# A change to a kernel

A Trainium2 kernel in raw Bass. Each change is traced through the code before it is run; then its result is given, and at the end why.

## The inputs

From the reference program:

~~~python
kernel_name = 'mk_seq_preln_d1_jaxref_r4_3ef11b'
_drawn_inputs = setup_inputs
def setup_inputs(seed: int=0):
    np.random.seed(seed)
    _w = jnp.asarray
    def _L0_attn_setup():
        import jax, jax.numpy as jnp
        import numpy as np
        HIDDEN = 1024
        NUM_HEADS = 32
        HEAD_DIM = HIDDEN // NUM_HEADS
        B, S = (2, 256)
        def _alibi_slopes(n):
            start = 2.0 ** (-2.0 ** (-(np.log2(n) - 3)))
            return np.array([start ** (i + 1) for i in range(n)], dtype=np.float32)
        key = jax.random.key(seed)
        k1, k2, k3, k4 = jax.random.split(key, 4)
        hidden_states = jax.random.normal(k1, (B, S, HIDDEN), jnp.float32)
        Wq = jax.random.normal(k2, (HIDDEN, HIDDEN), jnp.float32) * 0.02
        Wkv = jax.random.normal(k3, (HIDDEN, 2 * HEAD_DIM), jnp.float32) * 0.02
        Wo = jax.random.normal(k4, (HIDDEN, HIDDEN), jnp.float32) * 0.02
        return {'hidden_states': hidden_states, 'Wq': Wq, 'Wkv': Wkv, 'Wo': Wo}
    _L0_attn_in = _L0_attn_setup()
    def _L0_ffn_setup():
        import jax, jax.numpy as jnp
        import numpy as np
        IN_FEATURES = 1024
        def _dequantize(qweight, scale, zero_point):
            N, K_packed = qweight.shape
            groups = K_packed // 3
            p = qweight.reshape(N, groups, 3)
            v0 = p[:, :, 0] & 63
            v1 = p[:, :, 0] >> 6 & 63
            v2 = p[:, :, 1] & 63
            v3 = p[:, :, 2] & 63
            unpacked = jnp.stack([v0, v1, v2, v3], axis=2).reshape(N, groups * 4)
            unpacked = unpacked[:, :IN_FEATURES]
            return (unpacked.astype(jnp.float32) - zero_point) * scale
        key = jax.random.key(seed)
        k1, k2, k3, k4, k5 = jax.random.split(key, 5)
        x = jax.random.normal(k1, (8, 512, 1024), dtype=jnp.float32)
        qweight = jax.random.randint(k2, (1024, 768), 0, 1024, dtype=jnp.int32)
        weight_scale = jax.random.uniform(k3, (1024, 1), dtype=jnp.float32) * 0.02 + 0.001
        weight_zero_point = jax.random.uniform(k4, (1024, 1), dtype=jnp.float32) * 63.0
        bias = jax.random.normal(k5, (1024,), dtype=jnp.float32)
        return {'x': x, 'qweight': qweight, 'weight_scale': weight_scale, 'weight_zero_point': weight_zero_point, 'bias': bias}
    _L0_ffn_in = _L0_ffn_setup()
    _d = {'L0_attn_hidden_states': _L0_attn_in['hidden_states'], 'L0_attn_Wq': _L0_attn_in['Wq'], 'L0_attn_Wkv': _L0_attn_in['Wkv'], 'L0_attn_Wo': _L0_attn_in['Wo'], 'L0_ffn_qweight': _L0_ffn_in['qweight'], 'L0_ffn_weight_scale': _L0_ffn_in['weight_scale'], 'L0_ffn_weight_zero_point': _L0_ffn_in['weight_zero_point'], 'L0_ffn_bias': _L0_ffn_in['bias']}
    _x0 = _d['L0_attn_hidden_states']
    _d['L0_attn_hidden_states'] = jax.random.normal(jax.random.fold_in(jax.random.key(seed), 1), (4, 512, 1024), dtype=_x0.dtype)
    del _x0
    return _d
def setup_inputs(seed=0):
    import zlib
    import numpy as np
    out = dict(_drawn_inputs(seed))
    spreads = {}
    factors = {}
    for name, (base, spread) in spreads.items():
        noise = np.random.default_rng([zlib.crc32(name.encode()), seed]).standard_normal(out[name].shape)
        drawn = base * np.exp(spread * noise) if base else spread * noise
        out[name] = jnp.asarray(drawn.astype(out[name].dtype))
    for name, factor in factors.items():
        out[name] = (out[name] * factor).astype(out[name].dtype)
    return out
~~~

## The kernel

This version passes the check below. Parts that the changes do not touch are left out, as marked.

~~~python
from contextlib import ExitStack
import concourse.bass as bass
import numpy as np
from concourse import mybir
ALU = mybir.AluOpType
ACT = mybir.ActivationFunctionType
F32 = mybir.dt.float32
F32R = mybir.dt.float32r
BF16 = mybir.dt.bfloat16
I32 = mybir.dt.int32
P = 128
B, S, D = 4, 512, 1024
HEADS, HD = 32, 32
ROWS = B * S
CK = D // P
# ... lines 16 to 22 left out
R_BIAS, R_MAX, R_END = 96, 98, 100
KB_LEN = tuple(S - P * kb for kb in range(4))
PT_COLS = sum(KB_LEN)
# ... lines 26 to 28 left out
UNITS = tuple((kb, j, 1) for kb in (0, 1) for j in range(4)) + ((2, 0, 2), (2, 2, 2), (3, 0, 4))
# ... lines 30 to 37 left out
def at_least(eng, sem, value):
    if value <= 0:
        return
    eng.wait_ge(sem, value)
def layer(nc, x, x_t, wq, wkv, wo, qweight_t, rows, kpos, slopes, out_t, qh_d, ql_d, ext_d, wi_d, inv_d, o_d, st_d):
    ctx = ExitStack()
    with ctx:
        def sem(name):
            return ctx.enter_context(nc.semaphore(name))
        def tensors(stack, side="left"):
            def sb(name, shape, dt=F32):
                return stack.enter_context(nc.sbuf_tensor(name, shape, dt, side=side))
# ... lines 50 to 57 left out
        kst = sb("kst", [P, ROWS], F32R)
# ... lines 59 to 65 left out
        with ExitStack() as stage:
            sb = tensors(stage)
            xt0 = sb("xt0", [P, 2 * CK, S], F32R)
            qst = [xt0[:, 4 * i:4 * i + 4, :] for i in range(4)]
# ... lines 70 to 81 left out
            mean_b, rstd_b = sb("mean_b", [P, S]), sb("rstd_b", [P, 2, S])
            kt = sb("kt", [P, S])
            qt = sb("qt", [P, 2, S])
            qh, ql = sb("qh", [P, 2, S], F32R), sb("ql", [P, 2, S], F32R)
            qw, qi = sb("qw", [P, D], I32), sb("qi", [P, D], I32)
            ssq = sb("ssq", [P, 4])
            turned_st = sb("turned_st", [2 * TPB, P])
            wt = sb("wt", [P, D], F32R)
        with ExitStack() as stage:
            sb = tensors(stage)
            sb("place_of_q", [P, 2 * CK, S])
            pt = [sb(f"pt{i}", [P, 4, PT_ROW]) for i in range(2)]
            o_st = sb("o_st", [P, S])
        sb = tensors(ctx, "right")
        sb("to_512_bytes", [P, 40])
        woh, wol = sb("woh", [P, CK, D], F32R), sb("wol", [P, CK, D], F32R)
        o_a = sb("o_a", [P, CK, 2, S], F32R)
        ob, inv_b = sb("ob", [P, 4, S]), sb("inv_b", [P, 2, S])
        pr = sb("pr", [P, 2, S], F32R)
        acc = sb("acc", [P, S])
        ysn = sb("ysn", [P, S])
        outer.close()
        sb = tensors(ctx)
        x2 = [None, sb("x2_odd", [P, CK, S])]
        share_r = sb("share_r", [P, P], F32R)
        scal = sb("scal", [P, 3 * CK])
        zs = sb("zs", [P, CK])
        dev = sb("dev", [P, S])
        sb("unused", [P, 224])
        x2[0] = sb("x2_even", [P, CK, S])
        with ExitStack() as early:
            inv_1 = tensors(early)("inv_1", [P, CK, S])
        yh = sb("yh", [P, CK, S], F32R)
        with ExitStack() as early:
            o_b = tensors(early)("o_b", [P, CK, 2, S], F32R)
        wi = sb("wi", [P, CK, CK, P], F32R)
        yl = sb("yl", [P, CK, S], F32R)
        xc = sb("xc", [P, 3, S])
        p_s = ctx.enter_context(nc.psum_tensor("p_s", [P, 3, S], F32))
        p_st = ctx.enter_context(nc.psum_tensor("p_st", [P, 3, S], F32))
        p_o2 = ctx.enter_context(nc.psum_tensor("p_o2", [P, 2, S], F32))
        p_o, p_sum = p_o2[:, 0, :], p_o2[:, 1, :]
        p_q = (p_o, p_sum, p_s[:, 0, :], p_s[:, 1, :], p_s[:, 2, :])
        p_kv = p_st[:, 0, :]
        p_vt = p_st[:, 1, :].rearrange("p (i q) -> p i q", i=TPB)
        p_mean = p_st[:, 2, :]
        ring = [p_s[:, 0, :], p_s[:, 1, :], p_s[:, 2, :], p_st[:, 0, :], p_st[:, 1, :]]
        p_mean2, p_ysum, p_var = p_o, p_sum, p_st[:, 2, :]
        consts = sem("consts")
        xs_in = [sem(f"xs_in{c}") for c in range(CK)]
        x_in = [sem(f"x_in{i}") for i in range(3)]
        x_apart = [sem(f"x_apart{i}") for i in range(2)]
        kpos_in, ext_out = sem("kpos_in"), sem("ext_out")
        raw_in = [sem(f"raw_in{c}") for c in range(CK)]
        pair_done = sem("pair_done")
        kv_in, kv_hi, kv_lo, kv_low, kv_sum = (sem(n) for n in ("kv_in", "kv_hi", "kv_lo", "kv_low", "kv_sum"))
        wq_hi, wq_lo = sem("wq_hi"), sem("wq_lo")
        ln_stats, ln_aggr, ln_std, ln_rstd = (sem(n) for n in ("ln_stats", "ln_aggr", "ln_std", "ln_rstd"))
        st_out, mean_in, mean_done = sem("st_out"), sem("mean_in"), sem("mean_done")
        neg_mean, sq_done, st_turned, st_taken = (sem(n) for n in ("neg_mean", "sq_done", "st_turned", "st_taken"))
        rstd_in = sem("rstd_in")
        x_mid, x_hi, x_lo = sem("x_mid"), sem("x_hi"), sem("x_lo")
        kv_done, kt_done, k_done, vt_done, vst_done = (sem(n) for n in ("kv_done", "kt_done", "k_done", "vt_done", "vst_done"))
# ... lines 145 to 151 stand in the diff
        mx_clear = sem("mx_clear")
        s_done, max_done, mt_done, mh_done, ml_done = (sem(n) for n in ("s_done", "max_done", "mt_done", "mh_done", "ml_done"))
        st_done, exp_done, cut_done, add_done = sem("st_done"), sem("exp_done"), sem("cut_done"), sem("add_done")
        v_done, pv_done, o_taken, sums_taken, inv_done = (
            sem(n) for n in ("v_done", "pv_done", "o_taken", "sums_taken", "inv_done"))
        o_out, inv_out = sem("o_out"), sem("inv_out")
        wo_in = [sem(f"wo_in{i}") for i in range(4)]
        wo_hi, wo_lo = sem("wo_hi"), sem("wo_lo")
        rows_in, zs_done, share_done = sem("rows_in"), sem("zs_done"), sem("share_done")
        wi_in, wi_freed = [sem(f"wi_in{m}") for m in range(CK)], sem("wi_freed")
        x2_in = [[sem(f"x2_in{i}{h}") for h in range(2)] for i in range(2)]
        o_in = [sem(f"o_in{i}") for i in range(4)]
        inv_in = [sem(f"inv_in{i}") for i in range(2)]
        inv_1_in = [sem(f"inv_1_in{i}") for i in range(6)]
        o_norm, o_hi, o_lo = (sem(n) for n in ("o_norm", "o_hi", "o_lo"))
        tile_done, evicted = sem("tile_done"), sem("evicted")
        acc_done, pr_hi, pr_lo, summed = (sem(n) for n in ("acc_done", "pr_hi", "pr_lo", "summed"))
        centred, y_hi, y_lo, squared, sq_added = (sem(n) for n in ("centred", "y_hi", "y_lo", "squared", "sq_added"))
        ys_raw, dev_done, rstd_done, ysn_done = (sem(n) for n in ("ys_raw", "dev_done", "rstd_done", "ysn_done"))
        offset_done, pre_done, res_done = sem("offset_done"), sem("pre_done"), sem("res_done")
        stored = [[sem(f"stored{i}{h}") for h in range(2)] for i in range(2)]
        LASTB = B - 1
        BY_ACT = (6, 7, 4, 5) + tuple(range(2 * TPB, TILES))
        IN_ORDER = tuple(range(TPB)) + BY_ACT
        APART = {6: qi[:, :].bitcast(F32), 7: qw[:, :].bitcast(F32)}
        CENTRE = {4: (0, 1), 5: (2, 3), 6: (4, 5), 7: (6, 7)}
        TURN_M = (2, 3, 3)
        UNPACK = {2: 0, 6: 1}
        EARLY = {3: (4, 0, 4), 4: (0, 4, 8), 5: (0, 12, 8), 6: (0, 20, 8), 7: (0, 28, 4)}
        TURN_IN = ((5, 3), (4, 0), (4, 0))
        x_rows = x.rearrange("b s d -> (b s) d")
        xt_v = x_t.rearrange("b c p q -> b p c q")
        qw_v = qweight_t.rearrange("(a p j) n -> a j p n", a=2, j=3)
        st_v = st_d.rearrange("b (i p) -> b i p", p=P)
        wi_v = wi_d.rearrange("m p e n -> p m e n")
        pair = (qt[:, 0, :], qt[:, 1, :], mean_b[:, :], rstd_b[:, 0, :])
        LATER = {5: (8,), 6: (9,), 7: (10,)}
        WQ_ORDER = [u for c in range(CK) for u in (c,) + LATER.get(c, ())] + [11, 12, 13, 14, 15]
        PHASES = (("o", 0), ("o", 1), ("f", 0), ("o", 2), ("f", 1), ("o", 3), ("f", 2), ("f", 3))
        MEAN, YSUM, SQUARES = range(3)
        SPILL_AT = (0, P, 3 * P, 6 * P)
        BANK, BANK_AT = (0, 0, 1, 2), (0, P, 0, 0)
        BANK_LAST = (1, 1, 2, 3)
        def xt(b, low):
            return (xt0 if b % 2 == 0 else xt1)[:, CK * low:CK * low + CK, :]
        def x_tile(T):
            return APART[T] if T in APART else xin[:, T % 3, :]
        def x_landed(T):
            if T in APART:
                return x_apart[T % 2], 16
            return x_in[T % 3], 16 * sum(i % 3 == T % 3 and i not in APART for i in range(T + 1))
        def bank(n):
            return n % 5 if n <= CK * LASTB else (n - CK * LASTB - 1) % 2
        def bank_before(n):
            return max((i for i in range(n) if bank(i) == bank(n)), default=-1)
        def qw_loads(e):
            return sum(i % 4 != 1 for i in range(e + 1))
        def scores_of(n):
            qb = n % 4
            return p_s[:, BANK[qb], BANK_AT[qb]:BANK_AT[qb] + (qb + 1) * P]
        def place(k):
            return k if k < TURN_AT else k + 1
        def turned_stats(b):
            return (p_st[:, 1, :] if b == 0 else p_mean)[0:2 * TPB, 0:P]
        def turned_max(s):
            return p_st[:, (TURN_AT if s > 0 else 2) % 3, 0:P]
# ... lines 218 to 251 left out
        def _(sp):
# ... lines 253 to 260 left out
                elif T not in APART:
                    at_least(sp, ln_stats, 2 * before + 2)
                sp.dma_start(x_tile(T), x_rows[T * P:(T + 1) * P, :]).then_inc(x_landed(T)[0], 16)
            def load_xs(b, c):
                at_least(sp, x_lo, CK * (b - 1) + c + 1)
                sp.dma_start(xs[:, c, :], x_t[b, c]).then_inc(xs_in[c], 16)
            def store_stats(b):
                sp.wait_ge(st_taken, b + 1)
                sp.dma_start(st_v[b], turned_st[:, :]).then_inc(st_out, 16)
            def spread_stats(b):
                sp.wait_ge(st_out, 16 * (b + 1))
                if b > 0:
                    sp.wait_ge(mean_done, 1)
                    at_least(sp, x_mid, CK * b if b > 1 else 0)
                    sp.dma_start(mean_b[:, :], st_d[b:b + 1, 0:S].to_broadcast([P, S])).then_inc(mean_in, 16)
                at_least(sp, q_freed, CK * (b - 1))
                at_least(sp, kt_done, 4 * (b - 1))
                sp.dma_start(rstd_b[:, b % 2, :], st_d[b:b + 1, S:2 * S].to_broadcast([P, S])).then_inc(rstd_in, 16)
            def load_codes(e):
                if e % 4 != 1:
                    at_least(sp, unpacked, e)
                    sp.wait_ge(sq_done, BY_ACT.index(7) + 1)
                    sp.dma_start(qw[:, :], qw_v[e // 4, max(e % 4 - 1, 0)]).then_inc(qw_in, 16)
            def project(b):
                more = b < LASTB
                if more:
                    if b > 0:
                        load_x(4 * b + 7)
                        for c in range(CK):
                            load_xs(b + 1, c)
                    load_codes(2 * b)
                else:
                    load_codes(2 * b)
                    sp.wait_ge(q_done, CK * LASTB)
                    load_q(0)
                for m in range(CK):
                    if not more and m in (6, 7):
                        store_max(m - 6)
                    if not more and m in (2, 4, 6):
                        load_q(m // 2)
                    n = CK * b + m
                    sp.wait_ge(qh_done, n + 1)
                    sp.dma_start(qh_d[b, m], qh[:, m % 2, :].bitcast(F32)).then_inc(q_out[m % 2], 16)
                    sp.wait_ge(ql_done, n + 1)
                    sp.dma_start(ql_d[b, m], ql[:, m % 2, :].bitcast(F32)).then_inc(q_out[m % 2], 16)
                    if more and m == TURN_M[b] - 1:
                        store_stats(b + 1)
                    if more and m == TURN_M[b]:
                        spread_stats(b + 1)
                    if b < LASTB - 1 and m == 4:
                        for T in range(3):
                            load_x(4 * b + 8 + T)
                    if m in UNPACK:
                        e = 2 * b + UNPACK[m]
                        sp.wait_ge(wt_done, e + 1)
                        sp.dma_start(wi_v[:, :, e, :], wt[:, :].bitcast(F32).rearrange("p (m n) -> p m n", m=CK)).then_inc(wt_out, 16)
                        if UNPACK[m] == 0:
                            load_codes(e + 1)
            def load_q(s):
                b, g = s // GROUPS, s % GROUPS
                if g == 0 or s < 3:
                    for i in range(2):
# ... lines 323 to 328 stand in the diff
                sp.dma_start(qst[s % 4][R_BIAS:R_MAX, :, :].bitcast(F32),
                             ext_d[:, 4 * S * g:4 * S * (g + 1)].rearrange("r (j q) -> r j q", j=4)).then_inc(q_in[s % 4], 16)
            def store_max(s):
                sp.wait_ge(ml_done, s + 1)
                for r, src in enumerate((mh, ml)):
                    sp.dma_start(qst[s % 4][R_MAX + r:R_MAX + r + 1, :, :].bitcast(F32).rearrange("a j (t q) -> a (j t) q", t=4),
                                 src[:, s % 2, :].bitcast(F32)).then_inc(m_in[s % 2], 16)
            def store_o(s):
                b, g = s // GROUPS, s % GROUPS
                sp.wait_ge(o_taken, s + 1)
                sp.dma_start(o_d[b, g], o_st[:, :]).then_inc(o_out, 16)
            def load_wo(h):
                at_least(sp, wo_lo, h - 3)
                sp.dma_start(wo_half(ob, h), wo[h // 2, h % 2]).then_inc(wo_in[h % 4], 16)
            def attend(s):
                if 0 < s and s + 3 < STEPS:
                    at_least(sp, st_done, NU * s)
                    load_q(s + 3)
                if 0 < s < STEPS - 1:
                    store_max(s + 1)
                if s == 1:
                    sp.wait_ge(ql_done, CK * B)
                    for i in range(2):
                        sp.wait_ge(q_out[i], 32 * (B * CK // 2))
                    sp.wait_ge(wt_out, 16 * 2 * B)
                if 1 <= s <= HALVES:
                    load_wo(s - 1)
                for k in range(CK):
                    if k < 7 and s == (17 + k if k < 2 else 17 + 2 * k):
                        load_inv(k)
                    if s == (19 + 2 * k if k < 4 else 14 + 2 * k):
                        load_o(k)
                if s == STEPS - 2:
                    load_inv(7)
                    load_x2(0, 0)
                    load_x2(0, 1)
                if s == STEPS - 1:
                    for k in range(CK, CK + 4):
                        load_inv(k)
                        load_o(k)
                    load_inv(CK + 4)
                    load_inv(CK + 5)
                if s > 0:
                    store_o(s - 1)
                b = s // GROUPS - 1
                if s % GROUPS == 6 and b >= 0:
                    sp.wait_ge(inv_done, 16 * b + 16)
                    sp.dma_start(inv_d[b, :, :], sums[:, :]).then_inc(inv_out, 16)
            def load_x2(t, half):
                at_least(sp, stored[t % 2][half], 64 * (t // 2))
                if t == 0:
                    sp.wait_ge(st_done, NU * (STEPS - 2))
                if t == 1:
                    sp.wait_ge(pv_done, STEPS)
                    sp.wait_ge(max_done, 4 * HEADS_ALL)
                of = slice(4 * half, 4 * half + 4)
                sp.dma_start(x2[t % 2][:, of, :], xt_v[t][:, of, :]).then_inc(x2_in[t % 2][half], 16)
            def load_o(k):
                b, g = k // CK, k % CK
                if k < 4:
                    sp.wait_ge(wo_lo, HALVES)
                sp.wait_ge(o_out, 16 * k + 16)
# ... lines 391 to 397 left out
            def load_inv(k):
                b, g = k // CK, k % CK
                sp.wait_ge(inv_out, 16 * (b + 1))
                if own_place(k) is not None:
                    sp.wait_ge(st_done, NU * (STEPS - 1 if own_place(k) < 4 else STEPS))
# ... lines 403 to 494 left out
        def _(pool):
            def cut(s, kb):
                pool.wait_ge(exp_done, NU * s + UNITS_TO[kb])
                own = pt[s % 2][:, :, PT_AT[kb]:PT_AT[kb] + P]
                pool.affine_select(out=own, in_=own, compare_op=ALU.is_ge, fill=0.0, base=0, pattern=[[0, 4], [1, P]],
                                   channel_multiplier=-1).then_inc(cut_done, 1)
            def add(s, part):
                p = pt[s % 2]
                if part == 0:
                    pool.wait_ge(cut_done, 4 * s + 2)
                    pool.tensor_tensor(p[:, :, ADD_AT:ADD_AT + 3 * P], p[:, :, PT_AT[0] + P:PT_AT[0] + S],
                                       p[:, :, PT_AT[1]:PT_AT[1] + 3 * P], ALU.add).then_inc(add_done, 1)
                else:
                    pool.wait_ge(add_done, 2 * s + 1)
                    pool.wait_ge(cut_done, 4 * s + 3)
                    to = p[:, :, ADD_AT + P:ADD_AT + 3 * P]
                    pool.tensor_tensor(to, to, p[:, :, PT_AT[2]:PT_AT[2] + 2 * P], ALU.add).then_inc(add_done, 1)
            def o_normal(k):
                pool.wait_ge(o_in[k % 4], 16 * (k // 4) + 16)
                pool.wait_ge(*inv_landed(k))
                pool.tensor_tensor(ob[:, k % 4, :], ob[:, k % 4, :], inv_at(k), ALU.mult).then_inc(o_norm, 1)
            def o_low(k):
                pool.wait_ge(o_hi, k + 1)
                pool.tensor_tensor(o_part(k, 1), ob[:, k % 4, :], o_part(k, 0), ALU.subtract).then_inc(o_lo, 1)
            def add_x2(t, m):
                pool.wait_ge(evicted, tile_at("o", t, m) + 1)
                to = acc[:, :]
                if m == 1:
                    at_least(pool, pr_lo, 3 * (t - 1) + YSUM + 1 if t > 0 else 0)
                else:
                    pool.wait_ge(acc_done, 7 * t + m - 1)
                pool.tensor_tensor(to, x2_part(t, 0) if m == 1 else to, x2_part(t, m), ALU.add).then_inc(acc_done, 1)
            def add_square(t, m):
                k = CK * t + m
                pool.wait_ge(squared, k + 1)
                to = squares_of(t)
                if m > 1:
                    pool.wait_ge(sq_added, 7 * t + m - 1)
                elif t < LASTB:
                    at_least(pool, pre_done, CK * t)
                else:
                    pool.wait_ge(o_lo, CK * B)
                pool.tensor_tensor(to, xc_at(t, 0) if m == 1 else to, xc_at(t, m), ALU.add).then_inc(sq_added, 1)
            def y_low(m):
                k = CK * LASTB + m
                pool.wait_ge(y_hi, k + 1)
                pool.tensor_tensor(y_part(LASTB, m, 1), xc_at(LASTB, m), y_part(LASTB, m, 0), ALU.subtract).then_inc(y_lo, 1)
            def add_offset(t, m):
                pool.wait_ge(offset_done, m + 1)
                pool.tensor_tensor(x2_part(t, m), x2_part(t, m), xc[:, m % 3, :], ALU.add).then_inc(pre_done, 1)
            pool.memset(ident[:, :], 0.0).then_inc(consts, 1)
            pool.memset(share[:, :], 1.0 / D).then_inc(consts, 1)
            pool.memset(pick[:, :], 1.0).then_inc(consts, 1)
            pool.memset(mask[:, :], ABOVE).then_inc(consts, 1)
            pool.memset(eps[:, :], EPS).then_inc(consts, 1)
            pool.wait_ge(consts, 5)
            pool.affine_select(out=ident[:, :], in_=ident[:, :], compare_op=ALU.not_equal, fill=1.0, base=0,
                               pattern=[[-1, P]], channel_multiplier=1).then_inc(consts, 1)
            own = mask[:, S - P:S]
            pool.affine_select(out=own, in_=own, compare_op=ALU.is_ge, fill=LOWEST, base=0,
                               pattern=[[-1, P]], channel_multiplier=1).then_inc(consts, 1)
            for at in (0, 8):
                pool.memset(pick[:, at:at + 7], 0.0).then_inc(consts, 1)
            pool.memset(mr[:, 0, 0:TPB], 0.0).then_inc(consts, 1)
            for m in mx:
                pool.memset(m[:, :], 0.0).then_inc(mx_clear, 1)
# ... lines 561 to 566 stand in the diff
                add(s, 0)
                cut(s, 2)
                cut(s, 3)
                add(s, 1)
            for m in range(1, CK):
                add_x2(0, m)
            for t in (1, 2, 3):
                for m in range(CK):
                    if m > 0:
                        add_x2(t, m)
                    for i in (2 * m, 2 * m + 1):
                        if 0 < i < CK:
                            add_square(t - 1, i)
                    if t == 1 and m > 4:
                        o_normal(2 * CK + m - 5)
                        o_low(2 * CK + m - 5)
                    if t == 2 and m > 3:
                        o_normal(3 * CK + m - 4)
                if t == 1:
                    for k in range(2 * CK + 3, 3 * CK):
                        o_normal(k)
                        o_low(k)
                if t == 2:
                    for k in range(3 * CK, 3 * CK + 4):
                        o_low(k)
                    for k in range(3 * CK + 4, 4 * CK):
                        o_normal(k)
                        o_low(k)
            for m in range(CK):
                y_low(m)
                if m in (2, 4, 6):
                    add_square(LASTB, m // 2)
            for m in range(4, CK):
                add_square(LASTB, m)
            for m in range(CK):
                add_offset(LASTB, m)
        @block.tensor
        def _(pe):
            def mean():
                pe.wait_ge(consts, 9)
                pe.wait_ge(mx_clear, 2)
                for _ in range(6):
                    pe.matmul(p_mean[:, 0:P], share[:, :], mx[0][:, :], start=True, stop=True)
                for i in range(4):
                    pe.wait_ge(pair_done, i + 1)
                    last = pe.matmul(p_mean, share[:, :], pair[i], start=(i == 0), stop=(i == 3))
                last.then_inc(mean_done, 1)
            def turn_stats(b):
                pe.wait_ge(ln_rstd, TPB * (b + 1))
                at_least(pe, neg_mean, TPB * b)
                if b == 0:
                    pe.wait_ge(consts, 10)
                else:
                    pe.wait_ge(st_taken, b)
                if b == 1:
                    pe.wait_ge(x_mid, CK)
                pe.transpose(turned_stats(b), mr[:, b % 2, :], ident[:, :]).then_inc(st_turned, 1)
            def keys_values(b, c, low):
                if not low:
                    if c == 0:
                        pe.wait_ge(kv_lo, 1)
                        at_least(pe, kv_sum, b)
# ... lines 629 to 636 left out
            def queries(b, m, c, what):
# ... lines 638 to 645 left out
                else:
                    last = pe.matmul(dst, wh, xt(b, 1)[:, c, :], start=False, stop=(c == CK - 1))
                    if c == CK - 1:
                        last.then_inc(q_done, 1)
# ... lines 650 to 662 left out
                    else:
                        pe.wait_ge(x_hi, 1)
                    for what in range(2):
                        for m in range(together):
                            queries(b, m, c, what)
                        if (b, c, what) == (0, 0, 0):
                            keys_values(b, c, False)
                    keys_values(b, c, True)
                    for m in range(together):
                        queries(b, m, c, 2)
                    if b == 0 and c == 5:
                        turn_stats(0)
                for m in range(together, CK):
                    for c in range(CK):
                        for what in range(3):
                            queries(b, m, c, what)
                        if b == LASTB and m in EARLY and 0 <= c - EARLY[m][0] < EARLY[m][2]:
                            score(EARLY[m][1] + c - EARLY[m][0])
                        if b == LASTB and (m, c) == (6, 0):
                            turn_max(0)
                        if b == LASTB and (m, c) == (7, 5):
                            turn_max(1)
                        if b < LASTB and (m, c) == TURN_IN[b]:
                            turn_stats(b + 1)
                    if m == (7 if b == 0 else 4):
                        turn_v(b)
            def score(n):
                s, j, qb = n // 16, n // 4 % 4, n % 4
                b = s // GROUPS
                if n == 0:
                    pe.wait_ge(mx_clear, 2)
                    pe.wait_ge(q_freed, CK * LASTB + 1)
                    pe.wait_ge(kst_ext, B)
                    pe.wait_ge(k_done, 2)
                if n % 16 == 0:
                    pe.wait_ge(q_in[s % 4], 64 * (s // 4) + 64)
                if qb != 1:
                    at_least(pe, max_done, n - qb - 4 + BANK_LAST[qb] + 1)
                keys = (qb + 1) * P
                pe.matmul(scores_of(n), qst[s % 4][0:R_MAX, j, qb * P:(qb + 1) * P],
                          kst[0:R_MAX, b * S:b * S + keys], start=True, stop=True).then_inc(s_done, 1)
            def free_bank(s, at):
                before = RING * s + at - 3
                if before % RING == TURN_AT:
                    at_least(pe, ml_done, min(before // RING + 2, STEPS))
                elif before >= 0:
                    k = before % RING
                    pe.wait_ge(exp_done, NU * (before // RING) + (k if k < TURN_AT else k - 1) + 1)
            def turn_max(s):
                pe.wait_ge(max_done, 16 * s + 16)
                if s > 1:
                    free_bank(s - 1, TURN_AT)
                elif s == 1:
                    pe.wait_ge(ml_done, 1)
                pe.transpose(turned_max(s), mx[s % 2][:, :], ident[:, :]).then_inc(mt_done, 1)
            def score_t(s, k):
                kb, j, heads = UNITS[k]
                b = s // GROUPS
                if k == 0:
                    pe.wait_ge(m_in[s % 2], 32 * (s // 2) + 32)
                if s == 0 and k == 0:
                    pe.wait_ge(k_done, 2 * B)
# ... lines 725 to 732 stand in the diff
                    at_least(pe, o_taken, s)
                    if s == 0:
                        pe.wait_ge(q_freed, CK * B)
                pe.wait_ge(cut_done, 4 * s + kb + 1)
                for h in range(4):
                    last = pe.matmul(p_o[32 * h:32 * h + 32, kb * P:S], vst[:, TPB * b + kb, :],
                                     pt[s % 2][:, h, PT_AT[kb]:PT_AT[kb] + KB_LEN[kb]], start=(kb == 0), stop=(kb == 3),
                                     tile_position=(0, 32 * h), skip_group_check=True)
                if kb == 3:
                    last.then_inc(v_done, 1)
            def totals(s, part):
                b, g = s // GROUPS, s % GROUPS
                if part == 0:
                    at_least(pe, sums_taken, 2 * b if g == 0 else 0)
                    pe.wait_ge(add_done, 2 * s + 2)
                at, to = ((ADD_AT, slice(0, S)), (PT_AT[3], slice(2 * P, 3 * P)))[part]
                for h in range(4):
                    last = pe.matmul(p_sum[32 * h:32 * h + 32, to], pick[:, 7 - g:39 - g],
                                     pt[s % 2][:, h, at:at + to.stop - to.start], start=(g == 0 and part == 0),
                                     stop=(g == GROUPS - 1 and part == 1), tile_position=(0, 32 * h), skip_group_check=True)
                if part == 1:
                    last.then_inc(pv_done, 1)
            ORDER = "xuxuxTGxuxuxuxuGuxuxxuuxGxu"
            GROUP = (((0,), ()), ((1, 2, 3), ()), ((), (0, 1)))
            FIRST_AT = {(STEPS - 2, 6): 0, (STEPS - 2, 10): 1, (STEPS - 1, 3): 2, (STEPS - 1, 6): 3, (STEPS - 1, 9): 4}
            def attend(s):
                n, units, groups = 4 * (4 * s + AHEAD), 0, 0
                for what in ORDER:
                    if what == "u":
                        score_t(s, units)
                        units += 1
                        if (s, units) in FIRST_AT:
                            first_tiles(FIRST_AT[s, units])
                    elif what == "x":
                        for _ in range(2 if n % 4 == 0 else 1):
                            if n < 4 * HEADS_ALL:
                                score(n)
                            n += 1
                    elif what == "T":
                        if 0 < s < STEPS - 1:
                            turn_max(s + 1)
                    else:
                        kbs, parts = GROUP[groups]
                        groups += 1
                        for kb in kbs if s > 0 else ():
                            values(s - 1, kb)
                        for part in parts if s > 0 else ():
                            totals(s - 1, part)
            def free_bank_of(u):
                at_least(pe, evicted, u - 4)
                if u == 0:
                    pe.wait_ge(max_done, 4 * HEADS_ALL)
                    pe.wait_ge(wo_lo, HALVES)
                if u in (3, 4):
                    pe.wait_ge(exp_done, NU * STEPS)
            def out_part(t, m, c):
                u = tile_at("o", t, m)
                if c == 0:
                    free_bank_of(u)
                if m == 0:
                    pe.wait_ge(o_lo, CK * t + c + 1)
                cols = slice(m * P, (m + 1) * P)
# ... lines 795 to 875 left out
        def _(act):
# ... lines 877 to 901 left out
            def x_high(b, c):
                act.wait_ge(x_mid, CK * b + c + 1)
                if c == 0:
                    at_least(act, q_done, CK * (b - 1))
# ... lines 906 to 957 left out
            def exponentials(s, k):
                kb, j, heads = UNITS[k]
                u = NU * s + k
                act.wait_ge(st_done, u + 1)
                if k == 0:
                    at_least(act, pv_done, s - 1)
                    if s == 0:
                        act.wait_ge(q_done, CK * B)
                act.activation(pt[s % 2][:, j:j + heads, PT_AT[kb]:PT_AT[kb] + KB_LEN[kb]],
                               p_st[:, place(k) % 3, 0:heads * KB_LEN[kb]].rearrange("p (j q) -> p j q", j=heads),
# ... lines 968 to 1056 left out
            act.dma_start(kt[R_BIAS:R_END, :], kpos).then_inc(kpos_in, 16)
# ... lines 1058 to 1108 left out
        def _(dve):
# ... lines 1110 to 1147 left out
            def keys_values(b):
# ... lines 1149 to 1152 left out
                dve.wait_ge(kst_ext, B)
# ... lines 1154 to 1161 left out
                dve.tensor_copy(kst[0:96, cols], kt[0:96, :]).then_inc(k_done, 1)
                dve.wait_ge(k_done, 2 * b + 1)
                dve.tensor_tensor(kst[64:96, cols], kt[64:96, :], kst[64:96, cols], ALU.subtract).then_inc(k_done, 1)
            def scaled_q(n):
                b, m = n // CK, n % CK
                dve.wait_ge(q_done, n + 1)
# ... lines 1168 to 1298 left out
                dve.wait_ge(y_hi, k + 1)
                dve.tensor_tensor(y_part(t, m, 1), xc_at(t, m), y_part(t, m, 0), ALU.subtract).then_inc(y_lo, 1)
            def sum_centred(t):
                dve.scalar_tensor_tensor(out=acc[:, :], in0=p_mean2, scalar=-float(CK), in1=acc[:, :],
                                         op0=ALU.mult, op1=ALU.add).then_inc(ys_raw, 1)
            def chain(t, i):
                centre2(t, 2 * i)
                centre2(t, 2 * i + 1)
                if i == 0:
                    sum_centred(t)
                if i == 1:
                    pair_low(t, YSUM)
                if t < LASTB:
                    y_low(t, 2 * i)
                    y_low(t, 2 * i + 1)
            def rstd2(t, half):
                dve.wait_ge(dev_done, t + 1)
                of = slice(half * S // 2, (half + 1) * S // 2)
                dve.reciprocal(dev[:, of], dev[:, of]).then_inc(rstd_done, 1)
            def sum_normal(t):
                dve.wait_ge(rstd_done, 2 * t + 2)
                dve.wait_ge(summed, 3 * t + YSUM + 1)
                if t == LASTB:
                    dve.wait_ge(pre_done, CK * t)
                dve.tensor_tensor(ysn[:, :], p_ysum, dev[:, :], ALU.mult).then_inc(ysn_done, 1)
            def offset(t, m):
                dve.wait_ge(ysn_done, t + 1)
                dve.scalar_tensor_tensor(out=x2_part(t, m), in0=ysn[:, :], scalar=zs[:, m:m + 1], in1=x2_part(t, m),
                                         op0=ALU.mult, op1=ALU.add).then_inc(pre_done, 1)
            def evict_f(t, m):
                u, k = tile_at("f", t, m), CK * t + m
                dve.wait_ge(rstd_done, 2 * t + 2)
                at_least(dve, res_done, k - 1)
                if t == 2 and m < 2:
                    dve.wait_ge(o_lo, CK * B)
                dve.wait_ge(tile_done, u + 1)
                dve.scalar_tensor_tensor(out=scaled_at(t, m), in0=ring[u % 5], scalar=scal[:, m:m + 1], in1=dev[:, :],
                                         op0=ALU.mult, op1=ALU.mult).then_inc(evicted, 1)
            def result(t, m):
                dve.wait_ge(pre_done, CK * t + m + 1)
                dve.wait_ge(evicted, tile_at("f", t, m) + 1)
                dve.scalar_tensor_tensor(out=x2_part(t, m), in0=scaled_at(t, m), scalar=scal[:, 2 * CK + m:2 * CK + m + 1],
                                         in1=x2_part(t, m), op0=ALU.add, op1=ALU.add).then_inc(res_done, 1)
            for i in range(4):
                for c in (2 * i, 2 * i + 1):
                    dve.wait_ge(xs_in[c], 16)
                dve.tensor_tensor(pair[i], xs[:, 2 * i, :], xs[:, 2 * i + 1, :], ALU.add).then_inc(pair_done, 1)
            dve.wait_ge(mean_done, 1)
            dve.tensor_tensor(xt(0, 0)[:, 0, :], xs[:, 0, :], p_mean, ALU.subtract).then_inc(x_hi, 1)
            centre(0, 0)
            for c in range(CK):
                wq_low(c)
                x_low(0, c)
                if c + 1 < CK:
                    centre(0, c + 1)
                if c in (2, 3, 4, 5):
                    rstd(c - 2)
                if c in (1, 2, 3, 4):
                    moments(c - 1)
                for u in LATER.get(c, ()):
                    wq_low(u)
            for u in range(11, 2 * CK):
# ... lines 1361 to 1366 stand in the diff
                project(b)
            for s in range(STEPS):
                attend(s)
            for m in range(3):
                evict_o(0, m)
            o_normal(CK + 6)
            o_normal(CK + 7)
            for m in range(3, CK):
                for k in (CK + 2 * m - 6, CK + 2 * m - 5):
                    if k < 2 * CK:
                        o_low(k)
                evict_o(0, m)
                if m < CK - 1:
                    for part in range(4):
                        invert(LASTB, 4 * (m - 3) + part)
            pair_low(0, MEAN)
            for t in (1, 2, 3):
                for m in range(CK):
                    evict_o(t, m)
                    if m < 4:
                        chain(t - 1, m)
                    if m == 5:
                        pair_low(t - 1, SQUARES)
                    if m == 6:
                        rstd2(t - 1, 0)
                        rstd2(t - 1, 1)
                if t == 1:
                    dve.wait_ge(rows_in, 16)
                    dve.scalar_tensor_tensor(out=zs[:, :], in0=scal[:, CK:2 * CK], scalar=-1.0, in1=scal[:, 0:CK],
                                             op0=ALU.mult, op1=ALU.mult).then_inc(zs_done, 1)
                    dve.wait_ge(zs_done, 1)
                sum_normal(t - 1)
                offset(t - 1, 0)
                pair_low(t, MEAN)
                offset(t - 1, 1)
                for m in range(CK):
                    evict_f(t - 1, m)
                    result(t - 1, m)
                    if t == LASTB and m < 4:
                        chain(t, m)
                    if (t, m) == (LASTB, 7):
                        pair_low(LASTB, SQUARES)
                    if m + 2 < CK:
                        offset(t - 1, m + 2)
            rstd2(LASTB, 0)
            rstd2(LASTB, 1)
            sum_normal(LASTB)
            for m in range(CK):
                evict_f(LASTB, m)
                result(LASTB, m)
def build(nc, x, x_t, wq, wkv, wo, qweight_t, rows, kpos, slopes, out_t):
    qh_d = nc.dram_tensor("qh_d", [B, CK, P, S], F32, kind="Internal").ap()
    ql_d = nc.dram_tensor("ql_d", [B, CK, P, S], F32, kind="Internal").ap()
    ext_d = nc.dram_tensor("ext_d", [2, HEADS * S], F32, kind="Internal").ap()
    wi_d = nc.dram_tensor("wi_d", [CK, P, CK, P], F32, kind="Internal").ap()
    inv_d = nc.dram_tensor("inv_d", [B, P, S], F32, kind="Internal").ap()
    o_d = nc.dram_tensor("o_d", [B, CK, P, S], F32, kind="Internal").ap()
    st_d = nc.dram_tensor("st_d", [B, 2 * S], F32, kind="Internal").ap()
    layer(nc, x, x_t, wq, wkv, wo, qweight_t, rows, kpos, slopes, out_t, qh_d, ql_d, ext_d, wi_d, inv_d, o_d, st_d)
def feature_order():
    return np.array([S * (c // 4) + 4 * p + c % 4 for c in range(CK) for p in range(P)])
def slope_table():
# ... lines 1429 to 1434 left out
    one = np.ones(S, dtype=np.float32)
# ... lines 1436 to 1462 left out
~~~

## The check

Each version is built for the chip and then run in the instruction-level simulator with its race detector on. The run must end, and the outputs must be finite and agree with the reference within bounds. A version can fail by a data race, a semaphore race, a deadlock, NaN or inf, wrong values, a read of memory that it has not written, or a refusal by the build. The simulator fills memory that was never written with NaN and refuses most reads of bytes that still belong to an earlier tile. The race detector takes semaphore waits and drains, with what follows from them, as order. Queue order serves between TensorE's matmuls and transposes, except in the row-tile case below; on another engine it does not order a compute instruction's write after an earlier compute instruction's read, whatever the distance. It also counts as data races, when nothing orders them, two engines on one PSUM bank and 32-partition quadrant, reads included; two matmuls from different row tiles of one tiling mode into one bank and quadrant; and two Pool instructions in which different Q7 cores both read or both write the same 16 partitions, the cores being counted from each operand's start partition. A wait on an engine's compute instruction covers its earlier compute instructions. Most reads of SBUF or PSUM bytes last written under another tensor's name are refused, padding included.

## Change 1, to the kernel above

~~~diff
--- before.py
+++ after.py
@@ -145,7 +145,7 @@
         q_done, q_freed, qh_done, ql_done = sem("q_done"), sem("q_freed"), sem("qh_done"), sem("ql_done")
         q_out = [sem(f"q_out{i}") for i in range(2)]
         qw_in, unpacked, wt_done, wt_out = (sem(n) for n in ("qw_in", "unpacked", "wt_done", "wt_out"))
-        kst_ext = sem("kst_ext")
+        kst_ext, kst_clear, q_clear = sem("kst_ext"), sem("kst_clear"), sem("q_clear")
         table_in = sem("table_in")
         q_in = [sem(f"q_in{i}") for i in range(4)]
         m_in = [sem(f"m_in{i}") for i in range(2)]
@@ -323,6 +323,8 @@
                         sp.wait_ge(q_out[i], 32 * (b + 1) * CK // 2)
                 if s == 0:
                     sp.wait_ge(ext_out, 16)
+                if s < 4:
+                    sp.wait_ge(q_clear, s + 1)
                 for r, src in enumerate((qh_d, ql_d, qh_d)):
                     sp.dma_start(qst[s % 4][32 * r:32 * r + 32, :, :].bitcast(F32),
                                  src[b, g].rearrange("(j d) q -> d j q", j=4)).then_inc(q_in[s % 4], 16)
@@ -561,6 +563,14 @@
             pool.wait_ge(kv_in, 16)
             pool.wait_ge(kv_hi, 1)
             pool.tensor_tensor(wkv2[:, :, 64:P], raw_kv[:, :, :], wkv2[:, :, 0:64], ALU.subtract).then_inc(kv_lo, 1)
+            pool.wait_ge(kv_lo, 1)
+            pool.memset(kst[96:P, :].bitcast(F32), 0.0).then_inc(kst_clear, 1)
+            pool.wait_ge(q_done, CK * LASTB)
+            pool.wait_ge(kst_clear, 1)
+            for i in range(4):
+                at_least(pool, q_clear, i)
+                pool.memset(qst[i][96:P, :, :].bitcast(F32), 0.0).then_inc(q_clear, 1)
+            pool.wait_ge(q_clear, 4)
             for s in range(STEPS):
                 cut(s, 0)
                 cut(s, 1)
@@ -725,8 +735,8 @@
                 if s == 0 and k == 1:
                     pe.wait_ge(vst_done, B)
                 free_bank(s, place(k))
-                pe.matmul(p_st[:, place(k) % 3, 0:heads * KB_LEN[kb]], kst[0:R_END, b * S + kb * P:b * S + (kb + 1) * P],
-                          qst[s % 4][0:R_END, j:j + heads, kb * P:S], start=True, stop=True).then_inc(st_done, 1)
+                pe.matmul(p_st[:, place(k) % 3, 0:heads * KB_LEN[kb]], kst[:, b * S + kb * P:b * S + (kb + 1) * P],
+                          qst[s % 4][:, j:j + heads, kb * P:S], start=True, stop=True).then_inc(st_done, 1)
             def values(s, kb):
                 b = s // GROUPS
                 if kb == 0:
@@ -1361,6 +1371,7 @@
                 wq_low(u)
             rstd(6)
             dve.wait_ge(kpos_in, 16)
+            dve.wait_ge(kst_clear, 1)
             for i in range(B):
                 dve.tensor_copy(kst[R_BIAS:R_END, i * S:(i + 1) * S], kt[R_BIAS:R_END, :]).then_inc(kst_ext, 1)
             for b in range(B):
~~~

### Trace

1. The diff, hunk by hunk.
 - Semaphores: `kst_clear` and `q_clear` are added beside `kst_ext`.
 - SP `load_q`: for s < 4, a wait `q_clear >= s + 1` before the row DMAs into `qst[s % 4]`.
 - Pool: a wait on `kv_lo`, a memset of `kst[96:P, :]`, waits on `q_done` and `kst_clear`, four memsets of `qst[i][96:P]`, and a wait on `q_clear` 4, all before the first `cut`.
 - PE `score_t`: the operands grow from rows 0:R_END (100) to all 128 rows of `kst` and `qst`.
 - DVE: a wait on `kst_clear` before the copies into `kst[R_BIAS:R_END]`.

2. Semaphore budget. The Trainium skill's overview gives 256 per NeuronCore; some are reserved. The printed declarations come to roughly 146 including the arrays (8 `xs_in`, 8 `raw_in`, 8 `wi_in` and so on), so two more should fit. No tensor is added, so there is no space growth.

3. Who writes the newly read stationary rows? `score_t` now reads `kst` rows 100..127. The printed writers of `kst` are DVE copies into 0:96, the subtract into 64:96, the copies into 96:100, and now the memset over 96:128. The memset covers all ROWS = 2048 columns under the name `kst`, so rows 100..127 are 0. Rows 96..99 are cleared and then filled with the `kpos` values. If the memset came after that copy, the bias rows would be lost. DVE has `dve.wait_ge(kst_clear, 1)` before the loop over `i in range(B)`, so the clear comes first for all four blocks.

4. Does PE see that memset? At s=0, k=0 it waits `k_done >= 2 * B` = 8. DVE's `keys_values` carries `dve.wait_ge(kst_ext, B)` before the `k_done` copies, and the `kst_ext` increments follow the wait on `kst_clear`. The chain is Pool memset, `kst_clear`, DVE, `k_done`, PE. `score` reads rows 0:98 and waits `kst_ext` B itself, which carries the same order.

5. Who writes the newly read moving rows? `qst[i]` is `xt0[:, 4i:4i+4, :]`, the tensor that held x for even blocks. Before the clear, rows 100..127 hold x of block 2. Each memset covers rows 96..127 of one slot: i=0 planes 0..3, i=3 planes 12..15, all 16 planes of `xt0`. Afterwards `load_q` writes rows 0..95 (three DMAs of 32) and 96..97, and `store_max` writes 98..99. No printed line writes rows 100..127 again, so slots reused at s=4, s=17 or s=31 keep their zeros. The added products are 0 times 0, both operands being cleared, so no NaN and no change of value.

6. Could the memsets run while something still reads `xt0`? Pool waits `q_done >= CK * LASTB` = 24. `q_done` rises once per (b, m), so 24 means blocks 0, 1 and 2 are finished. The last query of block 2, m=7 c=7, is issued after `keys_values(2, 7, True)`. Matmuls complete in program order, so the key products are covered too. The writers of `xt(2, ...)` on ACT and DVE precede the matmuls that use their data. Block 3 uses `xt1`. The memset starts only after the last use of `xt0` as x.

7. Memset against DMA in the same slot. `load_q(0)` is called in `project(3)` after SP's own `q_done` 24, then waits `q_clear >= 1`. `load_q(1)`, `load_q(2)` and `load_q(3)` come at m=2, 4, 6 and wait 2, 3 and 4. The bias rows 96..97 are therefore written after the clear. What of `store_max`, with no new wait? `store_max(0)` is at m=6 and `store_max(1)` at m=7, both after `load_q(1)` on SP. `store_max(2)` is in `attend(1)` and `store_max(3)` in `attend(2)`, after the load at m=6. SP has passed the needed value each time. The detector takes a wait that the issuing sequencer has passed as order.

8. PE on the moving side: `score` waits `q_in[s % 4] >= 64 * (s // 4) + 64`. That is 4 DMAs of 16 per load, unchanged at 64 for s=0..3. Those DMAs follow the `q_clear` wait, so the memset is before the matmul transitively. `m_in` orders rows 98..99 as before.

9. Pool against Pool. A [96:P] operand has its cores counted from partition 96, so cores 0 and 1 do what cores 6 and 7 do for a full-height operand. The Trainium skill's GPSIMD page warns that consecutive Pool instructions are no barrier between cores.
 - The full-height `wkv2` subtract is followed by `pool.wait_ge(kv_lo, 1)` before the `kst` memset, and that wait covers earlier memsets and selects.
 - `kst_clear` is awaited before `qst[0]`.
 - `at_least(pool, q_clear, i)` separates the four: nothing for i=0, then 1, 2, 3.
 - The wait for 4 stands before `cut(0, 0)`, which is again full height.
 Each neighbouring pair with different core numbering has a semaphore wait between.

10. Deadlock? Pool now stops at `q_done` 24. Its next printed work is `cut(0, 0)`, needing `exp_done`, which needs block 3 anyway, so nothing between is held back. Reaching 24 needs from Pool only consts, `mx_clear` and `kv_lo`, all issued earlier. SP waits for `q_clear` only after `q_done` 24, and until `q_clear` 4 Pool waits on nothing from SP beyond that. DVE's wait for `kst_clear` needs `kv_lo`, hence `kv_in` and `kv_hi`; PE needs `kv_lo` for its first key matmul too. Where ACT raises `kv_hi` is left out, but `keys_values(0, 0, False)` requires it ahead of `turn_stats(0)`, so ACT has it early. No cycle shows.

11. Semaphore order. `q_clear` and `kst_clear` are raised only by Pool, serially, and never cleared. Each threshold has exactly one set of increments that meets it.

12. Legality. The memsets write SBUF as F32 through a bitcast, the same form the DMAs use for `qst`. Start partition 96 with 32 rows is a whole quadrant. The matmul has K=128, M=128 and at most 512 moving columns: 1 × 512 for kb=0, 2 × 256 for kb=2, 4 × 128 for kb=3. With 100 rows the operand already reached the fourth row quadrant, and the output bank is unchanged.

13. Weighing. The riskiest new access is the memset over `xt0` rows that later hold bias and maxima; `q_done` 24 bounds it before and `q_clear >= s + 1` after. On the key side `kst_clear` protects rows 96..99. Pool core renumbering is closed by a wait at every step. What remains is only the left-out code, for instance an early use of `kst` as scratch. The forecast is that the version passes.

Verdict before the run: it passes the check (chance of passing: 92 in 100).

### Result

The version passed the check. It also gave the right result on a Trainium2 chip.

## Why change 1 passed

A near version failed with a data race:

~~~text
RaceCondition: Serialization hazard (Pool instruction with Q7 core 6 writing SBUF partitions 96-111 then Pool instruction with Q7 core 0 writing SBUF partitions 96-111): the earlier instruction is Pool instruction #18 and engine Pool is only synchronized with Pool instructions through #9 when the current instruction issues; two Q7 cores both reading, or both writing, the same 16 SBUF partitions at the same time can corrupt data and hang the Pool engine (seen on trn2 hardware). Make the Pool engine wait for the earlier instruction's completion before it issues the current one.
Earlier instruction:
[cut]
~~~

From that version to this one:

~~~diff
--- before.py
+++ after.py
@@ -564,8 +564,12 @@
             pool.wait_ge(kv_hi, 1)
             pool.tensor_tensor(wkv2[:, :, 64:P], raw_kv[:, :, :], wkv2[:, :, 0:64], ALU.subtract).then_inc(kv_lo, 1)
+            pool.wait_ge(kv_lo, 1)
             pool.memset(kst[96:P, :].bitcast(F32), 0.0).then_inc(kst_clear, 1)
             pool.wait_ge(q_done, CK * LASTB)
+            pool.wait_ge(kst_clear, 1)
             for i in range(4):
+                at_least(pool, q_clear, i)
                 pool.memset(qst[i][96:P, :, :].bitcast(F32), 0.0).then_inc(q_clear, 1)
+            pool.wait_ge(q_clear, 4)
             for s in range(STEPS):
                 cut(s, 0)
~~~

The easiest place to break is Pool's order against itself. `kst[96:P, :]` and `qst[i][96:P, :, :]` start at partition 96, so Q7 cores 0 and 1 write partitions 96 to 127. The full-height `wkv2` subtract before them and the `cut` after them start at 0, so cores 6 and 7 serve those partitions. The rule comes from the message: two cores must not both write the same 16 partitions unless Pool waits for the earlier instruction. The GPSIMD skill page adds that consecutive Pool instructions are no barrier between cores.

`pool.wait_ge(kv_lo, 1)` separates the subtract from the first memset, and `pool.wait_ge(q_clear, 4)` separates the last memset from `cut(0, 0)`. The near version lacked both. Its message has core 6, then core 0, writing 96-111, with Pool synchronized only through #9. That direction fits a full-height instruction followed by a memset from 96, likely the subtract and the `kst` memset; the cut message does not name the pair. The `cut` side was not run as a separate fault.

The values hold because both clears precede their fills: DVE waits for `kst_clear` before filling rows 96 to 99, and `load_q` waits for `q_clear` at `s + 1`. Rows 100 to 127 then add 0 times 0.

The trace in hindsight. The forecast was right. Step 9 decided it: it found the changed core numbering and the waits at both ends. Steps 3, 5 and 7 closed the clear-before-fill order. Step 10 has one false statement: reaching 24 "needs from Pool only consts, `mx_clear` and `kv_lo`". DVE also waits for `kst_clear` before `project(b)`, so `kst_clear` belongs in the list. Pool issues that memset before waiting on `q_done`, so no cycle follows. Step 6 leans on left-out query lines for `together`, and step 10 on ACT raising `kv_hi` early. The simulator pass settles that no deadlock or race was found there, and step 13's doubt about early scratch use of `kst`. The chip run confirms only that its result was right.

To carry over. When a memset or other Pool operand starting at partition 96 is placed beside full-height Pool instructions, recount which Q7 core serves each 16 partitions and look for a semaphore wait on both sides. Also check that each clear precedes the fill of any rows it shares.
